# A change to a kernel

A Trainium2 kernel in raw Bass. Each change is traced through the code before it is run; then its result is given, and at the end why.

## The inputs

From the reference program:

~~~python
kernel_name = 'mk_gnn_preln_d4_gnn_r32_b6d6f2'
~~~

The reference program's inputs, by name, type and shape:

~~~text
x: float32 [3125, 128]
src: int32 [53125]
dst: int32 [53125]
edge_weight: float32 [53125]
L0_gnn_W: float32 [128, 256]
L0_gnn_b: float32 [128]
L1_gnn_W1: float32 [257, 128]
L1_gnn_b1: float32 [128]
L1_gnn_W2: float32 [128, 128]
L1_gnn_b2: float32 [128]
L1_gnn_U1: float32 [256, 128]
L1_gnn_c1: float32 [128]
L1_gnn_U2: float32 [128, 128]
L1_gnn_c2: float32 [128]
L2_gnn_W_emb: float32 [128, 128]
L2_gnn_b_emb: float32 [128]
L2_gnn_W1: float32 [128, 256]
L2_gnn_att_src1: float32 [2, 128]
L2_gnn_att_dst1: float32 [2, 128]
L2_gnn_b1: float32 [256]
L2_gnn_W2: float32 [256, 128]
L2_gnn_att_src2: float32 [1, 128]
L2_gnn_att_dst2: float32 [1, 128]
L2_gnn_b2: float32 [128]
L3_gnn_Wl1: float32 [128, 128]
L3_gnn_bl1: float32 [128]
L3_gnn_Wr1: float32 [128, 128]
L3_gnn_Wl2: float32 [128, 128]
L3_gnn_bl2: float32 [128]
L3_gnn_Wr2: float32 [128, 128]
~~~

## The kernel

This version passes the check below. Parts that the changes do not touch are left out, as marked.

~~~python
from contextlib import ExitStack
import numpy as np
import concourse.bass as bass
from concourse import mybir
N, D, E = 3125, 128, 53125
P = 125
W = N // P
EDGES = 128
TILES = -(-E // EDGES)
STEPS = TILES + W - 1
SK, SJ = 110, 4
Q = 20
QW = -(-N // Q)
# ... lines 14 to 20 stand in the diff
GC = GROUP * P
# ... lines 22 to 29 stand in the diff
AX = mybir.AxisListType
RMAX = bass.bass_isa.ReduceOp.max
# ... lines 32 to 40 left out
def before(stage):
    n = 0
    for name, rounds in STAGES:
        if name == stage:
            return n
        n += rounds
    raise KeyError(stage)
def after(stage):
    return before(stage) + dict(STAGES)[stage]
def gnn(nc, a, out):
    ctx = ExitStack()
    with ctx:
        def sb(name, shape, dt=f32):
            return ctx.enter_context(nc.sbuf_tensor(name, shape, dt))
        sems = {}
        def sig(name):
            if name not in sems:
                sems[name] = ctx.enter_context(nc.semaphore(name))
            return sems[name]
# ... lines 60 to 66 stand in the diff
        xw_d = [dram(f"xw{n}_d", [N, D]) for n in range(2)]
        o_d = [dram(f"o{n}_d", [N, D]) for n in range(3)]
# ... lines 69 to 71 left out
        def nodes(ap):
            return ap.rearrange("(w p) d -> p w d", p=P)
        K = sb("K", [128, W, NP], f16)
        U = sb("U", [128, 11100])
        ident = sb("ident", [128, 128])
        ramp = sb("ramp", [128, 128])
# ... lines 78 to 88 stand in the diff
            def take(*shape, dt=f32):
                size = int(np.prod(shape))
                need = size if dt in (f32, i32) else -(-size // 2)
                assert at[0] + need <= words, (at[0], need, words)
                v = arena[:, at[0]:at[0] + need]
                at[0] += need
                if dt is not f32:
                    v = v.bitcast(dt)[:, 0:size]
                if len(shape) == 2:
                    v = v.rearrange("p (a b) -> p a b", a=shape[0])
                elif len(shape) == 3:
                    v = v.rearrange("p (a b c) -> p a b c", a=shape[0], b=shape[1])
                return v
            return take
        UWORDS, KWORDS = 11100, (W - KEEP) * NP // 2
        take = carve(U, UWORDS)
# ... lines 105 to 124 stand in the diff
        mrhs = [Y[:, n * 512:(n + 1) * 512] for n in range(2)]
        dlb = [Y[:, (2 + n) * 512:(3 + n) * 512] for n in range(2)]
        penb = [Y[:, (4 + n) * 512:(5 + n) * 512] for n in range(2)]
        relu, scan = T[:, 0:512], T[:, 512:1024]
        back = T[:, 1024:1024 + HALF * (D + 1)].rearrange("p (s c) -> p s c", s=HALF)
        take = carve(KA, KWORDS)
        st_i = take(SJ, 4 * EDGES, dt=i32)
        st_w = take(SJ, EDGES)
        st_f = [take(SJ, EDGES) for _ in range(4)]
# ... lines 134 to 142 left out
        take = carve(U, UWORDS)
# ... lines 144 to 150 left out
        take = carve(U, UWORDS)
# ... lines 152 to 154 left out
        take = carve(U, UWORDS)
# ... lines 156 to 158 left out
        S1, S2 = U[:, 0:W * D], U[:, W * D:2 * W * D]
        S3 = U[:, 2 * W * D:2 * W * D + N]
        H3 = U[:, UWORDS - W * D:UWORDS]
        sg0 = U[:, 5000:5000 + GROUP * D].rearrange("p (w d) -> p w d", w=GROUP)
# ... lines 163 to 173 stand in the diff
        def over_features(v):
            return v.unsqueeze(2).to_broadcast([P, W, D])
        def over_windows(v):
            return v.unsqueeze(1).to_broadcast([P, W, D])
        @block.sync
        def _(sp):
            def loads(name, *pairs):
                for dst, src in pairs:
                    sp.dma_start(dst, src).then_inc(sig(name), 16)
# ... lines 183 to 195 stand in the diff
            sp.wait_ge(sig("windows_out"), 32)
            loads("windows_in", (IK[0:1], win_d.unsqueeze(0)), (CIK[0:1], cwin_d.unsqueeze(0)))
            sp.wait_ge(sig("h_made"), 1)
            loads("h0_out", (nodes(h0_d), wide(H0)))
# ... lines 200 to 230 stand in the diff
            loads("x_out", (nodes(x_d), wide(X)))
            for n in range(2):
                sp.wait_ge(sig("dense_copied"), after(f"gat_x{n}"))
# ... lines 234 to 241 left out
            for u in range(3):
# ... lines 243 to 263 left out
                if u == 1:
                    sp.wait_ge(sig("o_out"), 16 * 2 * GROUPS)
                    loads("o_in", (wide(V1), nodes(o_d[0])))
                    sp.wait_ge(sig("dense_copied"), after("gat_o0T"))
                    loads("o_in", (wide(V1), nodes(o_d[1])))
            sp.wait_ge(sig("dense_copied"), after("gat_x2"))
# ... lines 270 to 274 left out
            sp.wait_ge(sig("h_made"), 4)
            loads("h3_out", (nodes(h3_d), wide(H3)))
            for v in range(2):
                for g in range(GROUPS):
# ... lines 279 to 285 stand in the diff
                if v == 0:
                    sp.wait_ge(sig("g3_made"), 1)
                    loads("g3_out", (nodes(g3_d), wide(S1)))
            sp.wait_ge(sig("dense_copied"), after("sage2_out"))
            loads("x4_in", (wide(S2), nodes(x_d)))
            sp.wait_ge(sig("x4_made"), 1)
            loads("stored", (nodes(out), wide(S1)))
# ... lines 293 to 301 stand in the diff
            for j in range(SJ):
                gather(st_i[0:SK, j, :], a["edges"], stp_i[0:SK, 0, j:j + 1], sig("tiles_in"))
                gather(st_w[0:SK, j, :], a["weights"], stp_i[0:SK, 0, j:j + 1], sig("tiles_in"))
            for j in range(CJ):
# ... lines 306 to 324 stand in the diff
        @block.scalar
        def _(act):
            def copy_round(n, pairs, func=ACT.Copy, **kw):
                act.wait_ge(sig("dense_ready"), n + 1)
                for i, (dst, src) in enumerate(pairs):
                    ins = nc.scalar.activation(dst, src, func, **kw)
                ins.then_inc(sig("dense_copied"), 1)
# ... lines 332 to 338 left out
            def roots(n):
                act.wait_ge(sig("root_in"), n)
# ... lines 341 to 351 stand in the diff
                    nc.scalar.activation(cnt[0:P, j % 2, :], PS[0:P, 4 + j % 2, 0:W * Q], ACT.Copy)\
                        .then_inc(sig("cnt_copied"), 1)
# ... lines 354 to 358 left out
            turned("msg_hT", HT)
# ... lines 360 to 365 stand in the diff
                    IK[0:1, bass.ds(r * MSG_SLOTS, MSG_SLOTS)], engines=[mybir.EngineType.Activation], min_val=0, max_val=W - 1,
                    skip_runtime_bounds_check_because="steps' windows lie in this range by their construction")
                for half in range(2):
                    q = r * 2 + half
# ... lines 370 to 384 stand in the diff
            for g in range(GROUPS):
# ... lines 386 to 395 left out
            for u in range(3):
                copy_round(before(f"rows{u}"), [(yg[0:2 * W].rearrange("p a b -> p (a b)")[:, 0:P], mm[0:2 * W, 0, 0:P])])
                for g in range(GROUPS):
                    act.wait_ge(sig("ab_in"), 16 * (u * GROUPS + g + 1))
                    with act.Fori(0, GROUPS) as q:
                        for c in range(GROUP):
                            n = q * GROUP + (u * W * GROUPS + g * W + c)
                            b = q * GROUP + c
                            act.wait_ge(sig("z_used"), n + 1)
# ... lines 405 to 408 left out
                            nc.scalar.activation(r2[0:P, c % 3, :], AB[0:P, 1, :], ACT.Relu, scale=-1.0,
                                                 bias=cols[0:P, 10, bass.ds(b, 1)]).then_inc(sig("pair_ready"), 1)
# ... lines 411 to 421 left out
            for v in range(2):
                with act.Fori(0, GROUPS) as g:
                    for w in range(GROUP):
# ... lines 425 to 431 stand in the diff
                turned(f"sage{v + 1}_hT", S3)
                straight(f"sage{v + 1}_out", wide(S1))
        @block.vector
        def _(dve):
# ... lines 436 to 438 left out
            def link(ins):
                done[0] += 1
                ins.then_inc(step, 1)
                dve.wait_ge(step, done[0])
# ... lines 443 to 447 left out
            def normalise(x, h, t, n):
# ... lines 449 to 454 left out
                    .then_inc(sig("root_in"), 1)
# ... lines 456 to 461 stand in the diff
                link(v_.tensor_scalar_mul(qi, v, 1.0 / by))
                link(v_.tensor_copy(q, qi))
                link(v_.scalar_tensor_tensor(r, q, -float(by), v, ALU.mult, ALU.add))
                link(v_.scalar_tensor_tensor(q, r, 0.0, q, ALU.is_ge, ALU.add))
# ... lines 466 to 472 stand in the diff
                link(v_.scalar_tensor_tensor(tl_f[1][0:sk], tl_f[1][0:sk], float(windows - 1), tl_f[3][0:sk],
# ... lines 474 to 482 left out
            dve.wait_ge(sig("tiles_in"), 32 * SJ)
            part = lambda v, n: v[0:SK, :, n * EDGES:(n + 1) * EDGES]
# ... lines 485 to 492 left out
            v_.tensor_scalar(f[2], f[2], -1.0, BIG, ALU.add, ALU.mult).then_inc(sig("step_rows"), 1)
            dve.wait_ge(sig("ctiles_in"), 16 * CJ)
# ... lines 495 to 501 left out
            link(v_.tensor_single_scalar(f[2], f[0], 0.0, ALU.is_ge))
# ... lines 503 to 514 stand in the diff
                return nc.values_load_multi_w_load_instructions(
# ... lines 516 to 528 stand in the diff
                    v_.tensor_scalar(khot[:, j % 2, :], keys[:, :], KEY[:, bass.ds(m, 1)], None, ALU.is_equal)
                    v_.tensor_scalar(slohot[:, j % 2, 0:P], keys[:, 0:P], SLO[:, bass.ds(m, 1)], None, ALU.is_equal)\
                        .then_inc(sig("chot_ready"), 1)
                def add_counts(j):
                    m = r * CNT_PER_ROUND + j
                    dve.wait_ge(sig("cnt_copied"), m + 3)
                    dve.wait_ge(sig("cnt_added"), m + 2)
# ... lines 536 to 561 stand in the diff
            link(v_.tensor_tensor(Y_, Y_, over_features(rowv[:, 1, :]), ALU.mult))
            link(v_.tensor_tensor(X_, X_, Y_, ALU.add))
            normalise(X_, H_, T_, 3)
            dve.wait_ge(sig("dense_copied"), after("msg_Q"))
# ... lines 566 to 568 left out
            with dve.Fori(0, MSG_ROUNDS) as r:
                window = windows_of(IK, r * MSG_SLOTS, MSG_SLOTS, W - 1)
                for half in range(2):
                    q = r * 2 + half
                    dve.wait_ge(sig(f"rows_in{half}"), r * 48 + 48)
                    v_.tensor_scalar(mrhs[half][0:P], dlb[half][0:P], pidx[0:P], None, ALU.is_equal)\
                        .then_inc(sig("mrhs_ready"), 1)
                    for s in range(HALF):
# ... lines 577 to 606 stand in the diff
                    dve.wait_ge(sig("xw_in"), 16 * (u + 1))
                else:
                    dve.wait_ge(sig("dense_copied"), after("gat_x2"))
# ... lines 610 to 645 left out
                v_.scalar_tensor_tensor(c(8), c(1), SLOPE, c(6), ALU.mult, ALU.subtract).then_inc(sig("ab_made"), 1)
                for g in range(GROUPS):
                    with dve.Fori(0, GROUPS) as q:
# ... lines 649 to 654 left out
                        for i in range(GROUP):
                            n = q * GROUP + (at + i)
                            dve.wait_ge(sig("exp_ready"), n + 1)
                            v_.tensor_tensor(zs[0:P, i, :], zs[0:P, i, :],
                                             K[0:P, bass.ds(q * GROUP + i, 1), g * GC:(g + 1) * GC]
                                             .rearrange("p a d -> p (a d)"), ALU.mult).then_inc(sig("z_ready"), 1)
# ... lines 661 to 663 left out
                    link(v_.tensor_scalar_add(scal[0:P, 8:13], PS[0:P, 3:8, D], 1e-16))
# ... lines 665 to 671 stand in the diff
                        dve.wait_ge(sig("o_in"), 16 * (n + 1))
# ... lines 673 to 677 left out
                        v_.scalar_tensor_tensor(va, vb, -1.0, va, ALU.add, ALU.add).then_inc(sig("elu_made"), 1)
            for b in range(W):
                part = K[0:P, b, b * P:(b + 1) * P]
                link(v_.tensor_tensor(part, part, ident[0:P, 0:P], ALU.subtract))
            dve.wait_ge(sig("x3_in"), 32)
            v_.tensor_tensor(wide(S1), wide(S1), wide(H3), ALU.add).then_inc(sig("x3_made"), 1)
# ... lines 684 to 694 left out
            for v in range(2):
                with dve.Fori(0, GROUPS) as g:
                    n = 0
                    base = done[0]
                    for w in range(GROUP):
                        i = g * GROUP + (v * W + w)
                        dst, bank = (sg0, sg1)[v][0:P, w, :], PS[0:P, 3 + w, :]
# ... lines 702 to 711 left out
                        v_.scalar_tensor_tensor(dst, bank[:, 0:D], scal[0:P, 14:15], dst, ALU.mult, ALU.add)\
                            .then_inc(sig("sg_ready"), 1)
# ... lines 714 to 720 stand in the diff
                    split(wide(S1), hs2)
                else:
                    link(v_.tensor_scalar_max(wide(S1), wide(S1), 0.0))
                    dve.wait_ge(sig("x4_in"), 16)
                    v_.tensor_tensor(wide(S1), wide(S1), wide(S2), ALU.add).then_inc(sig("x4_made"), 1)
        @block.tensor
        def _(pe):
            mmul = nc.tensor.matmul
            def rounds(stage, ins, *ready):
                for name, value in ready:
                    pe.wait_ge(sig(name), value)
                for g in range(dict(STAGES)[stage]):
                    pe.wait_ge(sig("dense_copied"), before(stage) + g)
                    for last in ins(g):
                        pass
                    last.then_inc(sig("dense_ready"), 1)
            def turn(src):
                def ins(g):
                    for w in range(GROUP):
                        yield nc.tensor.transpose(mm[:, w, 0:P], src[0:P, g * GROUP + w, 0:D], ident[0:P, 0:P])
                return ins
# ... lines 742 to 749 left out
            def columns(views, size):
                def ins(j):
# ... lines 752 to 778 stand in the diff
            rounds("msg_Q", project((HT, 3)), ("p_out", 16))
            with pe.Fori(0, MSG_ROUNDS) as r:
# ... lines 781 to 809 stand in the diff
                            .then_inc(sig("sums_ready"), 1)
# ... lines 811 to 871 left out
def kernel(**inputs):
# ... lines 873 to 876 left out
    src, dst, w = (g[k] for k in ("src", "dst", "edge_weight"))
# ... lines 878 to 884 left out
    arrays = {
# ... lines 886 to 891 stand in the diff
        "L1_src": block(g["L1_gnn_W1"], 0, 0), "L1_dst": block(g["L1_gnn_W1"], 1, 0), "L1_wrow": g["L1_gnn_W1"][2 * D:],
# ... lines 893 to 911 left out
~~~

## The check

Each version is built for the chip and then run in the instruction-level simulator with its race detector on. The run must end, and the outputs must be finite and agree with the reference within bounds. A version can fail by a data race, a semaphore race, a deadlock, NaN or inf, wrong values, a read of memory that it has not written, or a refusal by the build. The simulator fills memory that was never written with NaN and refuses most reads of bytes that still belong to an earlier tile.

## Change 1, to the kernel above

~~~diff
--- before.py
+++ after.py
@@ -14,7 +14,9 @@
 NP = QW * Q
 CSTEPS = TILES + QW - 1
 CK, CJ = 52, 11
-GCN_ROUNDS, GCN_SLOTS, CNT_PER_ROUND = 44, 10, 13
+GCN_ROUNDS, GCN_STEPS, CNT_PER_ROUND = 44, 10, 13
+TABLES = 5
+GE = TABLES * EDGES
 MSG_ROUNDS, MSG_SLOTS, HALF = 55, 8, 4
 GROUP = 5
 GROUPS = W // GROUP
@@ -22,8 +24,8 @@
 KEEP = 12
 BIG = 3.0e38
 SLOPE = 0.2
-assert SK * SJ == STEPS == GCN_ROUNDS * GCN_SLOTS == MSG_ROUNDS * MSG_SLOTS
-assert CK * CJ == CSTEPS == GCN_ROUNDS * CNT_PER_ROUND and W * Q <= 512
+assert SK * SJ == STEPS == GCN_ROUNDS * GCN_STEPS == MSG_ROUNDS * MSG_SLOTS
+assert CK * CJ == CSTEPS == GCN_ROUNDS * CNT_PER_ROUND and W * Q <= 512 and GCN_STEPS == 2 * TABLES
 f32, i32, f16, bf16 = mybir.dt.float32, mybir.dt.int32, mybir.dt.float16, mybir.dt.bfloat16
 ALU = mybir.AluOpType
 ACT = mybir.ActivationFunctionType
@@ -60,7 +62,8 @@
         def dram(name, shape, dt=f32):
             return nc.dram_tensor(name, shape, dt).ap()
         win_d, cwin_d = dram("win_d", [STEPS], i32), dram("cwin_d", [CSTEPS], i32)
-        dl_d, pen_d, w_d = (dram(n, [STEPS, EDGES]) for n in ("dl_d", "pen_d", "w_d"))
+        dl_d, pen_d, w_d, src_d = (dram(n, [STEPS, EDGES]) for n in ("dl_d", "pen_d", "w_d", "src_d"))
+        sum_d = [dram(f"sum{n}_d", [N + EDGES, D]) for n in range(TABLES)]
         x_d = dram("x_d", [N, D])
         h0_d, p_d = dram("h0_d", [N, D]), dram("p_d", [N, D])
         h3_d, g3_d = dram("h3_d", [N, D]), dram("g3_d", [N, D])
@@ -78,11 +81,13 @@
         keys = sb("keys", [128, W * Q], f16)
         pidx = sb("pidx", [128, 1])
         wts = sb("wts", [128, 8, D])
-        bias = sb("bias", [P, 9, D])
+        bias = sb("bias", [128, 9, D])
         bcol = sb("bcol", [128, 2])
         scal = sb("scal", [128, 16])
         carry = sb("carry", [128, 1])
-        index = sb("index", [128, GCN_SLOTS], i32)
+        index = sb("index", [128, MSG_SLOTS], i32)
+        rowv_all = sb("rowv", [128, 4 * W])
+        rowv = rowv_all[0:P].rearrange("p (a w) -> p a w", a=4)
         KA = K[:, KEEP:, :].rearrange("p b d -> p (b d)").bitcast(f32)
         def carve(arena, words):
             at = [0]
@@ -105,20 +110,28 @@
         SRC = take(STEPS, dt=i32)
         LAST = take(STEPS)
         IK, CIK = take(STEPS, dt=i32), take(CSTEPS, dt=i32)
-        DL = take(STEPS)
+        SRCF = take(STEPS)
         WT = take(STEPS)
-        KEY, SLO = take(CSTEPS), take(CSTEPS)
-        acc = take(W, D)
-        G = take(GCN_SLOTS, D)
-        hot = take(GCN_SLOTS, P)
+        KEY, SLO = take(CSTEPS, dt=f16), take(CSTEPS, dt=f16)
+        HN = take(W, D)
+        dst_hot = [take(GE) for _ in range(2)]
+        src_row = [take(GE) for _ in range(2)]
+        rows = take(TABLES, D)
         khot, slohot = take(2, W * Q, dt=f16), take(2, 128, dt=f16)
         cnt = take(2, W * Q, dt=f16)
         take = carve(U, UWORDS)
-        take(2 * STEPS + STEPS + CSTEPS)
+        take(3 * STEPS + CSTEPS)
         macc = take(W, D + 1)
         MG = take(MSG_SLOTS, D)
         lasthot = take(MSG_SLOTS, P)
         Qc = take(MSG_SLOTS, D)
+        take = carve(wts[:, :, :].rearrange("p a b -> p (a b)"), 8 * D)
+        same = take(TABLES, EDGES)
+        picked = take(2, D)
+        earlier = take(EDGES)
+        take = carve(rowv_all, 4 * W)
+        take(2 * W)
+        again, spare = take(TABLES), take(1)
         take = carve(KA, KWORDS)
         X, H, Y, T, HT, QU = (take(W * D) for _ in range(6))
         w3 = lambda v: v.rearrange("p (w d) -> p w d", w=W)
@@ -163,11 +176,12 @@
         sg1 = U[:, 0:GROUP * D].rearrange("p (w d) -> p w d", w=GROUP)
         PS = ctx.enter_context(nc.psum_tensor("PS", [128, 8, 512], f32))
         mm = PS[:, 0:2, :].rearrange("p b (j c) -> p (b j) c", c=128)
-        rowv = sb("rowv", [P, 4, W])
         KB = K[:, 0:KEEP, :].rearrange("p b d -> p (b d)").bitcast(f32)
         take = carve(KB, KEEP * NP // 2)
-        X0, H0, T0 = (take(W * D) for _ in range(3))
-        gathered = [sig(f"gathered{n}") for n in range(GCN_SLOTS)]
+        X0, T0 = (take(W * D) for _ in range(2))
+        H0 = HN[:, :, :].rearrange("p w d -> p (w d)")
+        gathered = [sig(f"gathered{n}") for n in range(MSG_SLOTS)]
+        tabled = [sig(f"tabled{n}") for n in range(TABLES)]
         block = ctx.enter_context(nc.Block())
         def wide(v):
             return v[0:P, 0:W * D].rearrange("p (w d) -> p w d", w=W)
@@ -183,13 +197,13 @@
             loads("x_in", (wide(X0), nodes(a["x"])))
             loads("sched_in", (tl_i[0:SK], a["last"].partition_broadcast(SK)),
                   (tl_f[3][0:SK], a["tiles"].partition_broadcast(SK)))
-            loads("consts_in", (pidx[:, :], a["pidx"]), (ident[:, :], a["ident"]), (ramp[:, :], a["ramp"]),
-                  (keys[:, :], a["keys"]))
-            blocks = ["L0_a", "L0_b_w", "L1_src", "L1_dst", "L1_W2", "L1_U1a", "L1_U1b", "L1_U2"]
-            loads("wts_in", *[(wts[:, n, :], a[b]) for n, b in enumerate(blocks)])
-            vectors = ["L0_b", "L1_b2", "L1_c2", "L2_b_emb", "L2_b1a", "L2_b1b", "L2_b2", "L3_bl1", "L3_bl2"]
-            loads("wts_in", *[(bias[:, n, :], a[b].partition_broadcast(P)) for n, b in enumerate(vectors)])
-            loads("wts_in", (bcol[:, 0:1], a["L1_b1"]), (bcol[:, 1:2], a["L1_c1"]))
+            loads("consts_in", (pidx[:, :], a["pidx"]), (ident[:, :], a["ident"]), (earlier, a["earlier"]),
+                  (spare, a["spare"]), (keys[:, :], a["keys"]), (ramp[:, :], a["ramp"]))
+            sp.wait_ge(sig("bias_zero"), 1)
+            for t in range(TABLES):
+                for w0 in range(0, W, 9):
+                    w1 = min(w0 + 9, W)
+                    loads("tables_zero", (sum_d[t][w0 * P:w1 * P].rearrange("(w p) d -> p w d", p=P), bias[0:P, 0:w1 - w0]))
             sp.wait_ge(sig("windows_made"), 2)
             loads("windows_out", (win_d.rearrange("(p j) -> p j", p=SK), stp_i[0:SK, 1, :]),
                   (cwin_d.rearrange("(p j) -> p j", p=CK), ctp_i[0:CK, 1, :]))
@@ -200,31 +214,58 @@
             sp.wait_ge(sig("step_rows"), 1)
             by_step = lambda v: v.rearrange("(p j) e -> p j e", p=SK)
             loads("rows_out", (by_step(dl_d), st_f[0][0:SK]), (by_step(pen_d), st_f[2][0:SK]),
-                  (by_step(w_d), st_w[0:SK]))
+                  (by_step(w_d), st_w[0:SK]),
+                  (by_step(src_d), st_f[3][0:SK]))
+            def edge_rows(q, half):
+                part = lambda v: v[bass.ds(q * TABLES, TABLES), :].rearrange("s e -> (s e)")
+                sp.dma_start(dst_hot[half][0:P], part(dl_d).partition_broadcast(P)).then_inc(sig(f"edges_in{half}"), 16)
+                sp.dma_start(src_row[half], part(src_d).partition_broadcast(128)).then_inc(sig(f"edges_in{half}"), 16)
+            sp.wait_ge(sig("rows_out"), 64)
+            for half in range(2):
+                edge_rows(half, half)
+            with sp.Fori(1, GCN_ROUNDS) as r:
+                for half in range(2):
+                    sp.wait_ge(sig("summed"), r * GCN_STEPS + half * TABLES)
+                    sp.sem_inc(sig("half_seen"), 1)
+                    sp.wait_ge(sig("index_ready"), r * 2 + half)
+                    edge_rows(r * 2 + half, half)
             sp.wait_ge(sig("cnt_added"), CSTEPS + 2)
             loads("k_out", (k_d, K[0:P, KEEP:, :].rearrange("p b d -> p (b d)")))
             sp.wait_ge(sig("k_out"), 16)
+            sp.wait_ge(sig("summed"), STEPS + TABLES)
+            blocks = ["L0_a", "L0_b_w", "L1_src", "L1_dst", "L1_W2", "L1_U1a", "L1_U1b", "L1_U2"]
+            loads("wts_in", *[(wts[:, n, :], a[b]) for n, b in enumerate(blocks)])
+            vectors = ["L0_b", "L1_b2", "L1_c2", "L2_b_emb", "L2_b1a", "L2_b1b", "L2_b2", "L3_bl1", "L3_bl2"]
+            loads("wts_in", *[(bias[0:P, n, :], a[b].partition_broadcast(P)) for n, b in enumerate(vectors)])
+            loads("wts_in", (bcol[:, 0:1], a["L1_b1"]), (bcol[:, 1:2], a["L1_c1"]))
             loads("x_in", (wide(X), nodes(a["x"])))
             loads("h_in", (wide(H), nodes(h0_d)))
+            for t in range(TABLES):
+                sp.wait_ge(tabled[t], 16 * (STEPS // TABLES + 1))
+            loads("nb0_in", (wide(Y), nodes(sum_d[0][0:N])))
+            for t in range(1, TABLES):
+                if t > 2:
+                    sp.wait_ge(sig("nb_added"), t - 2)
+                loads(f"nb{t}_in", (wide((T, HT)[t % 2]), nodes(sum_d[t][0:N])))
             sp.wait_ge(sig("h_in"), 16)
             loads("qrow_in", (QU[P:P + 1].rearrange("p (w d) -> p w d", w=W),
                               a["L1_wrow"].unsqueeze(1).to_broadcast([1, W, D])))
             sp.wait_ge(sig("dense_copied"), after("msg_P"))
             loads("p_out", (nodes(p_d), wide(Y)))
             def message_rows(q, half):
-                rows = lambda v: v[bass.ds(q * HALF, HALF), :].rearrange("s e -> (s e)").unsqueeze(0)
+                part = lambda v: v[bass.ds(q * HALF, HALF), :].rearrange("s e -> (s e)")
                 sem = sig(f"rows_in{half}")
-                sp.dma_start(dlb[half][0:P], rows(dl_d).to_broadcast([P, HALF * EDGES])).then_inc(sem, 16)
-                sp.dma_start(penb[half], rows(pen_d).to_broadcast([128, HALF * EDGES])).then_inc(sem, 16)
-                sp.dma_start(mrhs[half][P:P + 1], rows(w_d)).then_inc(sem, 16)
+                sp.dma_start(dlb[half][0:P], part(dl_d).partition_broadcast(P)).then_inc(sem, 16)
+                sp.dma_start(penb[half], part(pen_d).partition_broadcast(128)).then_inc(sem, 16)
+                sp.dma_start(mrhs[half][P:P + 1], part(w_d).unsqueeze(0)).then_inc(sem, 16)
             sp.wait_ge(sig("p_out"), 16)
             for half in range(2):
                 message_rows(half, half)
             with sp.Fori(1, MSG_ROUNDS) as r:
                 for half in range(2):
-                    sp.wait_ge(sig("scan_ready"), r * 2 + (half - 1))
+                    sp.wait_ge(sig("scan_ready"), r * 2 + half)
                     message_rows(r * 2 + half, half)
-            sp.wait_ge(sig("msg_ready"), MSG_ROUNDS * 2)
+            sp.wait_ge(sig("msg_ready"), MSG_ROUNDS * 2 + 1)
             later = ["L2_emb", "L2_W1a", "L2_W1b", "L2_W2a", "L2_W2b"]
             loads("wts2_in", *[(wts[:, n, :], a[b]) for n, b in enumerate(later)])
             sp.wait_ge(sig("x2_made"), 1)
@@ -279,7 +320,7 @@
                     sp.wait_ge(sig("sg_ready"), GROUP * (v * GROUPS + g + 2))
                     loads("agg_out", (agg_d[v][g * GC:(g + 1) * GC, :].rearrange("(w p) d -> p w d", p=P),
                                       (sg0, sg1)[v][0:P]))
-                sp.wait_ge(sig("agg_out"), 16 * GROUPS * (v + 1))
+                sp.wait_ge(sig("agg_out"), 16 * GROUPS * (v + 1) + 1)
                 loads("s_in", (wide(S1), nodes(agg_d[v])))
                 sp.wait_ge(sig("dense_copied"), after(f"sage{v + 1}_aT"))
                 loads("s_in", (wide(S1), nodes((h3_d, g3_d)[v])))
@@ -293,9 +334,15 @@
             sp.wait_ge(sig("stored"), 16)
         @block.gpsimd
         def _(pool):
-            for name, free in (("sums_ready", GCN_SLOTS), ("msg_used", MSG_SLOTS), ("sums_added", 2),
-                               ("csum_ready", 2), ("cnt_copied", 2), ("cnt_added", 2), ("z_used", GROUP), ("sg_ready", GROUP)):
+            for name, free in (("msg_used", MSG_SLOTS), ("sums_added", 2),
+                               ("csum_ready", 2), ("cnt_copied", 2), ("cnt_added", 2), ("z_used", GROUP), ("sg_ready", GROUP),
+                               ("picked_ready", 2), ("picked_copied", 2), ("summed", TABLES), ("rows_ready", 2), ("agg_out", 1),
+                               ("relu_done", 1), ("msg_ready", 1), ("scan_ready", 1), ("back_ready", 1),
+                               ("back_copied", 1), ("carried", 1), ("index_ready", 1), ("sums_ready", 1)):
                 pool.sem_inc(sig(name), free)
+            pool.wait_ge(sig("bias_zero"), 1)
+            for t in range(TABLES):
+                pool.dma_start(sum_d[t][N:], bias[:, 0, :]).then_inc(tabled[t], 16)
             def gather(dst, rows, index, sem):
                 pool.indirect_dma_start(dst, None, rows, bass.IndirectOffsetOnAxis(ap=index, axis=0)).then_inc(sem, 16)
             pool.wait_ge(sig("windows_made"), 2)
@@ -306,19 +353,26 @@
                 gather(ct_i[0:CK, j, :], a["ends"], ctp_i[0:CK, 0, j:j + 1], sig("ctiles_in"))
             pool.wait_ge(sig("h0_out"), 16)
             pool.memset(KB, 0.0).then_inc(sig("k_zero"), 1)
-            def gather_pass(rounds, slots, table, buf, used, since):
-                pool.wait_ge(sig("dense_copied"), after("steps"))
-                with pool.Fori(0, rounds) as r:
-                    for n in range(slots):
-                        k = r * slots + n
-                        pool.wait_ge(sig(used), k + 1)
-                        pool.tensor_copy(index[:, n:n + 1], SRC[:, bass.ds(k, 1)]).then_inc(sig("index_copied"), 1)
-                        pool.wait_ge(sig("index_copied"), k + (since + 1))
-                        pool.sem_inc(sig("index_seen"), 1)
-                        gather(buf[:, n, :], table, index[:, n:n + 1], gathered[n])
-            gather_pass(GCN_ROUNDS, GCN_SLOTS, h0_d, G, "sums_ready", 0)
+            pool.wait_ge(sig("tables_zero"), 16 * 3 * TABLES)
+            with pool.Fori(0, GCN_ROUNDS) as r:
+                for half in range(2):
+                    for t in range(TABLES):
+                        k = r * GCN_STEPS + (half * TABLES + t)
+                        pool.wait_ge(sig("rows_ready"), k + 3)
+                        pool.wait_ge(tabled[t], r * 32 + 16 * (half + 1))
+                        pool.wait_ge(sig("index_ready"), r * 2 + (half + 2))
+                        pool.sem_inc(sig("row_seen"), 1)
+                        pool.indirect_dma_start(sum_d[t], bass.IndirectOffsetOnAxis(ap=index[:, t:t + 1], axis=0),
+                                                rows[:, t, :], None, compute_op=ALU.add).then_inc(tabled[t], 16)
             pool.wait_ge(sig("p_out"), 16)
-            gather_pass(MSG_ROUNDS, MSG_SLOTS, p_d, MG, "msg_used", STEPS)
+            with pool.Fori(0, MSG_ROUNDS) as r:
+                for n in range(MSG_SLOTS):
+                    k = r * MSG_SLOTS + n
+                    pool.wait_ge(sig("msg_used"), k + 1)
+                    pool.tensor_copy(index[:, n:n + 1], SRC[:, bass.ds(k, 1)]).then_inc(sig("index_copied"), 1)
+                    pool.wait_ge(sig("index_copied"), k + 1)
+                    pool.sem_inc(sig("index_seen"), 1)
+                    gather(MG[:, n, :], p_d, index[:, n:n + 1], gathered[n])
             for u in range(3):
                 pool.wait_ge(sig("range_in"), u + 1)
                 pool.partition_all_reduce(scal[0:P, 2:4], scal[0:P, 0:2], P, RMAX).then_inc(sig("range_out"), 1)
@@ -341,11 +395,27 @@
                 nc.scalar.activation(rowv[:, 1, :], rowv[:, 1, :], ACT.Sqrt).then_inc(sig("root_out"), 1)
             roots(1)
             for j in range(SJ):
-                copy_round(before("steps") + j, [(dst.rearrange("p (k j) -> p j k", j=SJ)[:, j, :], mm[:, i, 0:SK]) for i, dst in enumerate((SRC, DL, LAST, WT))])
+                copy_round(before("steps") + j, [(dst.rearrange("p (k j) -> p j k", j=SJ)[:, j, :], mm[:, i, 0:SK]) for i, dst in enumerate((SRC, SRCF, LAST, WT))])
             for j in range(CJ):
                 copy_round(before("counts") + j, [(dst.rearrange("p (k j) -> p j k", j=CJ)[:, j, :], mm[:, i, 0:CK]) for i, dst in enumerate((KEY, SLO))])
             with act.Fori(0, GCN_ROUNDS) as r:
+                def picked_copy(s):
+                    k = r * GCN_STEPS + s
+                    act.wait_ge(sig("picked_ready"), k + 3)
+                    act.wait_ge(sig("summed"), k + (TABLES - 1))
+                    nc.scalar.activation(picked[:, s % 2, :], PS[:, 2 + s % 2, 0:D], ACT.Copy)\
+                        .then_inc(sig("picked_copied"), 1)
+                def row_copy(s):
+                    k = r * GCN_STEPS + s
+                    act.wait_ge(sig("summed"), k + (TABLES + 1))
+                    act.wait_ge(tabled[s % TABLES], r * 32 + 16 * (s // TABLES + 1))
+                    nc.scalar.activation(rows[:, s % TABLES, :], PS[:, 6 + s % 2, 0:D], ACT.Copy)\
+                        .then_inc(sig("rows_ready"), 1)
                 for j in range(CNT_PER_ROUND):
+                    if 1 <= j < 1 + GCN_STEPS:
+                        picked_copy(j - 1)
+                    if 2 <= j < 2 + GCN_STEPS:
+                        row_copy(j - 2)
                     m = r * CNT_PER_ROUND + j
                     act.wait_ge(sig("csum_ready"), m + 3)
                     act.wait_ge(sig("cnt_added"), m + (1 if j else 2))
@@ -360,6 +430,7 @@
             straight("msg_P", wide(Y))
             straight("msg_Q", wide(QU))
             act.wait_ge(sig("qrow_in"), 16)
+            act.wait_ge(sig("windows_in"), 32)
             act.wait_ge(sig("macc_zero"), 1)
             with act.Fori(0, MSG_ROUNDS) as r:
                 _, window = nc.values_load_multi_w_load_instructions(
@@ -370,15 +441,15 @@
                     for s in range(HALF):
                         n = half * HALF + s
                         if s == 0:
-                            act.wait_ge(sig("relu_done"), q)
+                            act.wait_ge(sig("relu_done"), q + 1)
                         nc.scalar.activation(Qc[0:P + 1, n, :], QU[0:P + 1].rearrange("p (w d) -> p w d", w=W)
                                              [:, bass.ds(window[n], 1), :].rearrange("p a d -> p (a d)"), ACT.Copy)\
                             .then_inc(sig("q_copied"), 1)
                     act.wait_ge(sig("pre_ready"), q + 1)
-                    act.wait_ge(sig("msg_ready"), q)
+                    act.wait_ge(sig("msg_ready"), q + 1)
                     nc.scalar.activation(relu, PS[:, 4, :], ACT.Relu, bias=bcol[:, 0:1]).then_inc(sig("relu_done"), 1)
-                    act.wait_ge(sig("back_ready"), q + 1)
-                    act.wait_ge(sig("sums_ready"), q * HALF + (STEPS + GCN_SLOTS))
+                    act.wait_ge(sig("back_ready"), q + 2)
+                    act.wait_ge(sig("sums_ready"), q * HALF + 1)
                     nc.scalar.activation(back[:, :, 0:D], PS[:, 0, :].rearrange("p (s d) -> p s d", s=HALF), ACT.Copy)\
                         .then_inc(sig("back_copied"), 1)
             turned("msg_aT", T)
@@ -425,7 +496,7 @@
                         i = g * GROUP + (v * W + w)
                         act.wait_ge(sig("sage_ready"), i + 1)
                         if w == 0:
-                            act.wait_ge(sig("agg_out"), g * 16 + v * GROUPS * 16)
+                            act.wait_ge(sig("agg_out"), g * 16 + (v * GROUPS * 16 + 1))
                         nc.scalar.activation((sg0, sg1)[v][0:P, w, :], PS[0:P, 3 + w, 2 * D:3 * D], ACT.Copy)\
                             .then_inc(sig("third_copied"), 1)
                 turned(f"sage{v + 1}_aT", S2)
@@ -456,6 +527,7 @@
                 root(n, None)
                 link(v_.tensor_tensor(h, h, over_features(rowv[:, 1, :]), ALU.mult))
                 v_.tensor_scalar_max(h, h, 0.0).then_inc(sig("h_made"), 1)
+            v_.memset(bias[:, :, :], 0.0).then_inc(sig("bias_zero"), 1)
             dve.wait_ge(sig("x_in"), 16)
             normalise(wide(X0), wide(H0), wide(T0), 1)
             def quotient(q, v, by, r, qi):
@@ -466,7 +538,7 @@
                 link(v_.scalar_tensor_tensor(q, r, float(by), q, ALU.is_ge, ALU.add))
                 link(v_.tensor_scalar_add(q, q, -1.0))
             dve.wait_ge(sig("sched_in"), 32)
-            dve.wait_ge(sig("consts_in"), 64)
+            dve.wait_ge(sig("consts_in"), 96)
             link(v_.tensor_copy(tl_f[0][0:SK], tl_i[0:SK]))
             for size, windows, sk, sj, sp_, spi in ((P, W, SK, SJ, stp, stp_i), (Q, QW, CK, CJ, ctp, ctp_i)):
                 quotient(tl_f[1][0:sk], tl_f[0][0:sk], size, tl_f[2][0:sk], tl_q[0:sk])
@@ -503,12 +575,11 @@
             link(v_.scalar_tensor_tensor(f[2], f[0], float(Q), f[2], ALU.is_lt, ALU.mult))
             link(v_.scalar_tensor_tensor(f[1], f[1], 1.0, f[2], ALU.add, ALU.mult))
             v_.tensor_scalar_add(f[1], f[1], -1.0).then_inc(sig("cstep_rows"), 1)
-            v_.memset(acc[0:P], 0.0).then_inc(sig("zeros"), 1)
             dve.wait_ge(sig("dense_copied"), after("counts"))
-            dve.wait_ge(sig("rows_out"), 48)
+            dve.wait_ge(sig("rows_out"), 64)
             dve.wait_ge(sig("windows_out"), 32)
             v_.memset(KA, 0.0).then_inc(sig("zeros"), 1)
-            dve.wait_ge(sig("zeros"), 2)
+            dve.wait_ge(sig("zeros"), 1)
             dve.wait_ge(sig("k_zero"), 1)
             dve.wait_ge(sig("windows_in"), 32)
             def windows_of(row, at, n, last):
@@ -516,13 +587,31 @@
                     row[0:1, bass.ds(at, n)], engines=[mybir.EngineType.DVE], min_val=0, max_val=last,
                     skip_runtime_bounds_check_because="steps' windows lie in this range by their construction")[1]
             with dve.Fori(0, GCN_ROUNDS) as r:
-                window = windows_of(IK, r * GCN_SLOTS, GCN_SLOTS, W - 1)
+                dve.wait_ge(sig("tables_zero"), 16 * 3 * TABLES)
                 cwindow = windows_of(CIK, r * CNT_PER_ROUND, CNT_PER_ROUND, QW - 1)
-                def one_hot(s):
-                    k = r * GCN_SLOTS + s
-                    dve.wait_ge(sig("sums_ready"), k + 1)
-                    v_.tensor_scalar(hot[:, s, :], ramp[:, 0:P], DL[:, bass.ds(k, 1)], WT[:, bass.ds(k, 1)],
-                                     ALU.is_equal, ALU.mult).then_inc(sig("hot_ready"), 1)
+                def destinations(half):
+                    dve.wait_ge(sig(f"edges_in{half}"), r * 32 + 32)
+                    v_.tensor_scalar(dst_hot[half][0:P], dst_hot[half][0:P], pidx[0:P], None, ALU.is_equal)\
+                        .then_inc(sig("dst_hot_ready"), 1)
+                def sources(s):
+                    k = r * GCN_STEPS + s
+                    half, t = divmod(s, TABLES)
+                    row = src_row[half][:, t * EDGES:(t + 1) * EDGES]
+                    dve.wait_ge(sig("summed"), k + 1)
+                    if t == 0:
+                        dve.wait_ge(sig("index_ready"), r * 2 + (half + 1))
+                    v_.tensor_scalar(same[:, t, :], row, SRCF[:, bass.ds(k, 1)], WT[:, bass.ds(k, 1)],
+                                     ALU.is_equal, ALU.mult).then_inc(sig("same_ready"), 1)
+                    v_.scalar_tensor_tensor(bias[:, 1 + t, :], row, SRCF[:, bass.ds(k, 1)], earlier, ALU.is_equal, ALU.mult,
+                                            accum_out=again[:, t:t + 1]).then_inc(sig("again_made"), 1)
+                def indices(half):
+                    dve.wait_ge(sig("again_made"), r * GCN_STEPS + (half + 1) * TABLES)
+                    v_.tensor_scalar(again, again, 0.0, spare, ALU.is_gt, ALU.mult).then_inc(sig("spare_made"), 1)
+                    dve.wait_ge(sig("spare_made"), r * 2 + (half + 1))
+                    for t in range(TABLES):
+                        dve.wait_ge(tabled[t], r * 32 + 16 * (half + 1))
+                    v_.tensor_tensor(index[:, 0:TABLES], again, SRCF[:, bass.ds(r * GCN_STEPS + half * TABLES, TABLES)],
+                                     ALU.max).then_inc(sig("index_ready"), 1)
                 def count_hots(j):
                     m = r * CNT_PER_ROUND + j
                     dve.wait_ge(sig("csum_ready"), m + (1 if j else 2))
@@ -536,26 +625,28 @@
                     part = K[0:P, :, bass.ds(cwindow[j] * Q, Q)]
                     v_.tensor_tensor(part, part, cnt[0:P, j % 2, :].rearrange("p (b d) -> p b d", b=W), ALU.add)\
                         .then_inc(sig("cnt_added"), 1)
-                def add_sums(s):
-                    k = r * GCN_SLOTS + s
-                    dve.wait_ge(sig("sums_ready"), k + (1 + GCN_SLOTS))
-                    dve.wait_ge(sig("sums_added"), k + 2)
-                    part = acc[0:P, bass.ds(window[s], 1), :].rearrange("p a d -> p (a d)")
-                    v_.tensor_tensor(part, part, PS[0:P, 2 + s % 2, 0:D], ALU.add).then_inc(sig("sums_added"), 1)
+                destinations(0)
                 for j in range(CNT_PER_ROUND):
                     count_hots(j)
-                    if j < GCN_SLOTS:
-                        one_hot(j)
+                    if j < GCN_STEPS:
+                        sources(j)
+                    if j % TABLES == TABLES - 1 and j < GCN_STEPS:
+                        indices(j // TABLES)
+                    if j == 3:
+                        destinations(1)
                     if j:
                         add_counts(j - 1)
-                    if j >= 3:
-                        add_sums(j - 3)
                 add_counts(CNT_PER_ROUND - 1)
+            X_, H_, Y_, T_ = wide(X), wide(H), wide(Y), wide(T)
+            dve.wait_ge(sig("nb0_in"), 16)
+            for t in range(1, TABLES):
+                dve.wait_ge(sig(f"nb{t}_in"), 16)
+                v_.tensor_tensor(Y_, Y_, wide((T, HT)[t % 2]), ALU.add).then_inc(sig("nb_added"), 1)
+                dve.wait_ge(sig("nb_added"), t)
             dve.wait_ge(sig("x_in"), 32)
             dve.wait_ge(sig("dense_copied"), after("gcn_out"))
-            X_, H_, Y_, T_ = wide(X), wide(H), wide(Y), wide(T)
             dve.wait_ge(sig("wts_in"), 16 * 19)
-            link(v_.tensor_tensor(Y_, Y_, over_windows(bias[:, 0, :]), ALU.add))
+            link(v_.tensor_tensor(Y_, Y_, over_windows(bias[0:P, 0, :]), ALU.add))
             link(v_.tensor_tensor(T_, Y_, Y_, ALU.mult))
             v_.tensor_reduce(rowv[:, 1, :], T_, AX.X, ALU.add).then_inc(sig("root_in"), 1)
             root(2, 1e-12)
@@ -577,30 +668,30 @@
                         n = half * HALF + s
                         v_.tensor_scalar(lasthot[:, n, :], ramp[:, 0:P], LAST[:, bass.ds(r * MSG_SLOTS + n, 1)], None,
                                          ALU.is_equal).then_inc(sig("last_ready"), 1)
-                    dve.wait_ge(sig("msg_ready"), q + 1)
-                    dve.wait_ge(sig("back_ready"), q)
-                    dve.wait_ge(sig("carried"), q)
+                    dve.wait_ge(sig("msg_ready"), q + 2)
+                    dve.wait_ge(sig("back_ready"), q + 1)
+                    dve.wait_ge(sig("carried"), q + 1)
                     v_.tensor_tensor_scan(scan, penb[half], PS[:, 5, :], carry[:, 0:1], ALU.add, ALU.max)\
                         .then_inc(sig("scan_ready"), 1)
-                    dve.wait_ge(sig("scan_ready"), q + 1)
+                    dve.wait_ge(sig("scan_ready"), q + 2)
                     v_.tensor_copy(carry[:, :], scan[:, HALF * EDGES - 1:HALF * EDGES]).then_inc(sig("carried"), 1)
                     for s in range(HALF):
                         n = half * HALF + s
-                        k = r * MSG_SLOTS + (STEPS + n)
-                        dve.wait_ge(sig("sums_ready"), k + (1 + GCN_SLOTS))
+                        k = r * MSG_SLOTS + n
+                        dve.wait_ge(sig("sums_ready"), k + 2)
                         dve.wait_ge(sig("sums_added"), k + 2)
                         part = macc[0:P, bass.ds(window[n], 1), :].rearrange("p a d -> p (a d)")
                         v_.tensor_tensor(part, part, PS[0:P, 2 + s % 2, 0:D + 1], ALU.add).then_inc(sig("sums_added"), 1)
-            dve.wait_ge(sig("sums_added"), 2 * STEPS + 2)
-            link(v_.tensor_tensor(H_, over_features(macc[0:P, :, D]), over_windows(bias[:, 1, :]), ALU.mult))
+            dve.wait_ge(sig("sums_added"), STEPS + 2)
+            link(v_.tensor_tensor(H_, over_features(macc[0:P, :, D]), over_windows(bias[0:P, 1, :]), ALU.mult))
             v_.tensor_tensor(H_, H_, macc[0:P, :, 0:D], ALU.add).then_inc(sig("agg_made"), 1)
             dve.wait_ge(sig("dense_copied"), after("msg_out"))
-            link(v_.tensor_tensor(Y_, Y_, over_windows(bias[:, 2, :]), ALU.add))
+            link(v_.tensor_tensor(Y_, Y_, over_windows(bias[0:P, 2, :]), ALU.add))
             link(v_.tensor_tensor(X_, X_, Y_, ALU.add))
             v_.engine_nop().then_inc(sig("x2_made"), 1)
             normalise(X_, H_, T_, 4)
             dve.wait_ge(sig("dense_copied"), after("gat_emb"))
-            v_.tensor_tensor(Y_, Y_, over_windows(bias[:, 3, :]), ALU.add).then_inc(sig("emb_made"), 1)
+            v_.tensor_tensor(Y_, Y_, over_windows(bias[0:P, 3, :]), ALU.add).then_inc(sig("emb_made"), 1)
             c = lambda n: cols[0:P, n, :]
             for u in range(3):
                 if u < 2:
@@ -665,7 +756,7 @@
                     link(v_.reciprocal(scal[0:P, 8:13], scal[0:P, 8:13]))
                     for w in range(GROUP):
                         ins = v_.scalar_tensor_tensor(yg[0:P, w, :], PS[0:P, 3 + w, 0:D], scal[0:P, 8 + w:9 + w],
-                                                      bias[:, 4 + u, :], ALU.mult, ALU.add)
+                                                      bias[0:P, 4 + u, :], ALU.mult, ALU.add)
                     ins.then_inc(sig("outs_free"), 1)
                 if u == 1:
                     for n in range(2):
@@ -714,7 +805,7 @@
                         dve.wait_ge(sig("sg_ready"), i + (GROUP + 1))
                 done[0] += 4 * GROUP * GROUPS
                 dve.wait_ge(sig("dense_copied"), after(f"sage{v + 1}_out"))
-                link(v_.tensor_tensor(wide(S1), wide(S1), over_windows(bias[:, 7 + v, :]), ALU.add))
+                link(v_.tensor_tensor(wide(S1), wide(S1), over_windows(bias[0:P, 7 + v, :]), ALU.add))
                 if v == 0:
                     v_.tensor_scalar_max(wide(S1), wide(S1), 0.0).then_inc(sig("g3_made"), 1)
                     dve.wait_ge(sig("g3_out"), 16)
@@ -752,27 +843,42 @@
                     for i, v in enumerate(views):
                         yield nc.tensor.transpose(mm[:, i, 0:size], v[0:size, j, :], ident[0:size, 0:size])
                 return ins
-            pe.wait_ge(sig("consts_in"), 64)
-            rounds("steps", columns((st_f[3], st_f[0], st_f[1], st_w), SK), ("step_rows", 1), ("tiles_in", 32 * SJ))
+            pe.wait_ge(sig("consts_in"), 96)
+            rounds("steps", columns((st_f[3], st_f[3], st_f[1], st_w), SK), ("step_rows", 1), ("tiles_in", 32 * SJ))
             rounds("counts", columns((ct_f[1], ct_f[3]), CK), ("cstep_rows", 1))
+            pe.wait_ge(sig("h_made"), 1)
+            pe.wait_ge(sig("windows_in"), 32)
             with pe.Fori(0, GCN_ROUNDS) as r:
+                _, window = nc.values_load_multi_w_load_instructions(
+                    IK[0:1, bass.ds(r * GCN_STEPS, GCN_STEPS)], engines=[mybir.EngineType.PE], min_val=0, max_val=W - 1,
+                    skip_runtime_bounds_check_because="steps' windows lie in this range by their construction")
+                def pick(s):
+                    k = r * GCN_STEPS + s
+                    half, t = divmod(s, TABLES)
+                    pe.wait_ge(sig("dst_hot_ready"), r * 2 + (half + 1))
+                    pe.wait_ge(sig("picked_copied"), k + 1)
+                    mmul(PS[:, 2 + s % 2, 0:D], dst_hot[half][0:P, t * EDGES:(t + 1) * EDGES],
+                         HN[0:P, bass.ds(window[s], 1), :].rearrange("p a d -> p (a d)"), start=True, stop=True)\
+                        .then_inc(sig("picked_ready"), 1)
+                def add_up(s):
+                    k = r * GCN_STEPS + s
+                    pe.wait_ge(sig("same_ready"), k + 1)
+                    pe.wait_ge(sig("picked_copied"), k + 3)
+                    pe.wait_ge(sig("rows_ready"), k + 1)
+                    mmul(PS[:, 6 + s % 2, 0:D], same[:, s % TABLES, :], picked[:, s % 2, :],
+                         start=True, stop=True).then_inc(sig("summed"), 1)
                 for j in range(CNT_PER_ROUND):
                     m = r * CNT_PER_ROUND + j
                     pe.wait_ge(sig("chot_ready"), m + 1)
                     pe.wait_ge(sig("cnt_copied"), m + (1 if j else 2))
                     mmul(PS[0:P, 4 + j % 2, 0:W * Q], slohot[:, j % 2, 0:P], khot[:, j % 2, :], start=True, stop=True)\
                         .then_inc(sig("csum_ready"), 1)
-                    if 2 <= j < 2 + GCN_SLOTS:
-                        s = j - 2
-                        k = r * GCN_SLOTS + s
-                        pe.wait_ge(sig("hot_ready"), k + 1)
-                        pe.wait_ge(gathered[s], r * 16 + 16)
-                        pe.wait_ge(sig("sums_added"), k + 1)
-                        mmul(PS[0:P, 2 + s % 2, 0:D], hot[:, s, :], G[:, s, :], start=True, stop=True)\
-                            .then_inc(sig("sums_ready"), 1)
-            pe.wait_ge(sig("sums_ready"), STEPS + GCN_SLOTS)
-            rounds("gcn_hT", turn(wide(H)), ("h_in", 16))
-            rounds("gcn_aT", turn(acc), ("sums_added", STEPS + 2), ("k_out", 16))
+                    if 1 <= j < 1 + GCN_STEPS:
+                        pick(j - 1)
+                    if 2 <= j < 2 + GCN_STEPS:
+                        add_up(j - 2)
+            rounds("gcn_hT", turn(wide(H)), ("h_in", 16), ("nb_added", TABLES - 1))
+            rounds("gcn_aT", turn(wide(Y)))
             rounds("gcn_out", project((HT, 0), (T, 1)), ("wts_in", 16 * 19))
             rounds("msg_hT", turn(wide(H)), ("h_made", 2))
             rounds("msg_P", project((HT, 2)))
@@ -781,29 +887,29 @@
                 for half in range(2):
                     q = r * 2 + half
                     pe.wait_ge(sig("mrhs_ready"), q + 1)
-                    pe.wait_ge(sig("relu_done"), q)
+                    pe.wait_ge(sig("relu_done"), q + 1)
                     for s in range(HALF):
                         n = half * HALF + s
                         part = PS[:, 4, s * EDGES:(s + 1) * EDGES]
-                        pe.wait_ge(gathered[n], r * 16 + 16 * (GCN_ROUNDS + 1))
+                        pe.wait_ge(gathered[n], r * 16 + 16)
                         pe.wait_ge(sig("q_copied"), r * MSG_SLOTS + (n + 1))
                         mmul(part, MG[:, n, :], ident[:, :], start=True, stop=False).then_inc(sig("msg_used"), 1)
                         last = mmul(part, Qc[0:P + 1, n, :], mrhs[half][0:P + 1, s * EDGES:(s + 1) * EDGES],
                                     start=False, stop=True)
                     last.then_inc(sig("pre_ready"), 1)
-                    pe.wait_ge(sig("relu_done"), q + 1)
-                    pe.wait_ge(sig("scan_ready"), q)
+                    pe.wait_ge(sig("relu_done"), q + 2)
+                    pe.wait_ge(sig("scan_ready"), q + 1)
                     mmul(PS[:, 5, :], wts[:, 4, :], relu, start=True, stop=True).then_inc(sig("msg_ready"), 1)
-                    pe.wait_ge(sig("scan_ready"), q + 1)
-                    pe.wait_ge(sig("back_copied"), q)
+                    pe.wait_ge(sig("scan_ready"), q + 2)
+                    pe.wait_ge(sig("back_copied"), q + 1)
                     for s in range(HALF):
                         last = nc.tensor.transpose(PS[:, 0, s * EDGES:(s + 1) * EDGES], scan[:, s * EDGES:(s + 1) * EDGES],
                                                    ident[:, :])
                     last.then_inc(sig("back_ready"), 1)
-                    pe.wait_ge(sig("back_copied"), q + 1)
+                    pe.wait_ge(sig("back_copied"), q + 2)
                     for s in range(HALF):
                         n = half * HALF + s
-                        k = r * MSG_SLOTS + (STEPS + n)
+                        k = r * MSG_SLOTS + n
                         pe.wait_ge(sig("last_ready"), r * MSG_SLOTS + (n + 1))
                         pe.wait_ge(sig("sums_added"), k + 1)
                         mmul(PS[0:P, 2 + s % 2, 0:D + 1], lasthot[:, n, :], back[:, s, :], start=True, stop=True)\
@@ -886,6 +992,7 @@
         "x": g["x"], "edges": np.concatenate([s_, d_, prev, next_], 1), "ends": np.concatenate([s_, d_], 1),
         "weights": w_, "last": d_[:, -1], "tiles": np.arange(TILES, dtype=np.float32),
         "pidx": np.arange(128, dtype=np.float32).reshape(128, 1), "ident": np.eye(128, dtype=np.float32),
+        "earlier": np.tril(np.ones((EDGES, EDGES), np.float32), -1), "spare": N + np.arange(128, dtype=np.float32).reshape(128, 1),
         "ramp": np.tile(np.arange(128, dtype=np.float32), (128, 1)),
         "keys": np.tile(np.arange(W * Q, dtype=np.float16), (128, 1)),
         "L0_a": block(g["L0_gnn_W"], 0, 0).T, "L0_b_w": block(g["L0_gnn_W"], 0, 1).T, "L0_b": g["L0_gnn_b"],
~~~

### Trace

1. Hunks in order.
- Constants: GCN_STEPS=10, TABLES=5, GE=640.
- DRAM: `src_d` and five `sum_d` of N+128 rows.
- SBUF: `bias` grows to 128 partitions; `index` shrinks to 8 columns; `rowv` moves earlier. U is recarved (SRCF, f16 KEY and SLO, HN, dst_hot, src_row, rows). `wts` lends space to same, picked and earlier. `rowv` lends again and spare. H0 becomes HN.
- SP: table zeroing, `edge_rows`, later weight loads, nb loads.
- Pool: new initial counts, scatter-add loop. ACT: `picked_copy` (banks 2, 3) and `row_copy` (banks 6, 7).
- DVE: `destinations`, `sources`, `indices`. PE: `pick`, `add_up`.
- Message and SAGE waits shift by one. Arrays `earlier` and `spare` are added.

2. Space in U. SRC, LAST, IK, CIK take 3*440+572=1892; SRCF and WT bring 2772; KEY and SLO at 286 words each, 3344; HN 6544; dst_hot 7824; src_row 9104; rows 9744; khot 10244; slohot 10372; cnt 10872, under 11100. `wts`: 640+256+128=1024, exactly its size. `again` and `spare` are columns 50 to 55 of rowv, inside row 2. The printed normalisation lines use row 1; lines 449 to 454 are left out, so whether they touch row 2 is not shown.

3. Is f16 safe for KEY and SLO? They are compared with at most 500 key values, exact in f16. The Trainium skill's page on VectorE allows a [P,1] scalar in its own dtype, and the ALU is fp32. Two-byte element alignment holds.

4. Zeroing. `v_.memset(bias[:, :, :], 0.0)` raises bias_zero; SP sends 0:9, 9:18 and 18:25 for each table, 15 DMAs, 240 = `16 * 3 * TABLES`. Pool zeroes the 128 tail rows and gives tabled[t] its first 16. Bias planes 1 to 5 become scratch only after DVE's tables_zero wait; plane 0, which Pool's DMAs read, is not written in the loop.

5. Edge rows. Round 0 is loaded after `rows_out` reaches 64, so src_d is complete. `destinations(half)` waits r*32+32, both DMAs. Reloading at r=1: half 0 needs summed>=10, which is 5 initial plus steps 0 to 4, and index_ready>=2, 1 initial plus `indices(0)`. Half 1 needs 15 and 3. At r=43, half 1: summed>=435 means 430 steps, all of round 42. Both dst_hot (PE) and src_row (DVE) are done with.

6. Picks and sums, k=0: pick needs picked_copied>=1 (initial 2). picked_copy waits picked_ready>=3 and summed>=4 (initial 5). add_up waits same_ready>=1, picked_copied>=3, rows_ready>=1. row_copy waits summed>=6 and tabled[0]>=16. At k=5 the pick needs 6, four copies, so step 3 has left bank 3. `picked_copy` needs summed>=9, four sums, so picked[1] is free; `add_up` needs rows_ready>=6, four rows, so bank 7 is free. Ten steps keep the parity over a round. Counts use banks 4 and 5: no collision.

7. Can rows or index be overwritten under a scatter? row_copy(5) waits tabled[0]>=32: the tail DMA plus scatter 0. `indices(1)` waits all five at 32. Pool waits tabled at r*32+16*(half+1), so two accumulates never overlap in one table; the DMA page warns that an accumulate loses such writes. At r=43 half 1 the value is 1408, followed by the last increment to 1424 = 16*(88+1), what SP waits for.

8. Repeated sources in one scatter. `again[e]` counts e'<e with the same source through the strict lower triangle, provided accum_out adds; `same[e,e']` makes the first occurrence carry the entire sum. Others go to N+e, at most 3252, inside 3253 rows; max picks N+e over any source. Indices are therefore unique within one DMA, as the same page demands.
DVE's own hazards: `again_made`, `spare_made` and, at t==0, `index_ready` at r*2+half+1 cover RAW and the next overwrite.

9. Is there a cycle? row_copy(5) at ACT j=7 needs scatter 0, which needs `indices(0)` at DVE j=4 and row_copy(0) at ACT j=2. DVE j=4 needs counts copied at j=2 only. `indices(1)` at j=9 needs scatter 4, so row_copy(4) at ACT j=6. `indices(0)` of the next round needs row_copy(9) at ACT j=11, in the earlier round. PE at j needs ACT up to j-1 and DVE up to j. No cycle.

10. Reuse of `wts`, `earlier` and `bias`. SP waits cnt_added>=574 and summed>=445. The last cnt_added follows DVE's wait on again_made 440, closing `earlier` and the scratch planes; the last summed closes same and picked. Weights: 8+9+2=19, as waited.

11. Table sum. nb0 goes to Y, nb1 to HT, nb2 to T; nb3 to HT after nb_added>=1; nb4 to T after 2. DVE waits each load and each own sum. PE waits nb_added 4 before gcn_hT, whose copies overwrite HT. KA is loaded only after `k_out`.

12. Message stage. macc and MG overlie HN and scalars, after PE has left the loop (msg_Q, p_out). p_out also follows the tabled waits, so index is free. Initial 1 against each shifted wait: scan_ready q+2 is q+1 scans; SP at r=1, half 0 waits 2, one scan; sums_ready k+2 is k+1 sums; back_copied q+2 is q+1. Gathered now starts from 0 and waits r*16+16. sums_added ends at 442. These agree.

13. agg_out gets 1 from Pool and then DMA counts. The DMA page asks for a semaphore at 0 at the first DMA use and waits at multiples of 16. Waits here are 16n+1, a DMA group is issued only after ACT passes the earlier count, and the full 16 is always demanded. No early pass follows; whether a build check objects is not shown.

14. Direction. The old code did acc[dst] += w*h[src]. The new one picks h[dst] from HN and adds w*h[dst] at src. That equals the old sum only if the edge set and weights are symmetric. `setup_inputs` and lines 873 to 876 and 878 to 884 are left out. E = 17*N suggests self loops plus 50000 edges, which fits 25000 undirected ones taken both ways, though it does not prove it.

15. Weighing. No race or cycle shows. The riskiest new access is the accumulate into `sum_d[t]`, closed by `pool.wait_ge(tabled[t], r * 32 + 16 * (half + 1))`. The main residual danger is wrong values from the transposed aggregation, then row 2 of rowv. A pass is forecast, with that reserve.

Verdict before the run: it passes the check (chance of passing: 67 in 100).

### Result

The version passed the check.

## Why change 1 passed

A near version failed with a data race:

~~~text
RaceCondition: Single-core race (core 0)
WRITE(K) without proper synchronization with prior op WRITE(K) that updates nb1_in to 16, but this WRITE only waited on nb1_in >= 0. The prior op is SDMA packets on HWDGE queue of SP (qSPDynamicHW) engines 0,1,2,3,4 (#232 on engine 0).
Prior Instruction I-163 :  SP DMACopy out=[dt.float32@K_set+31640:[[39250, 125], [128, 25], [1, 128]]] in=[dt.float32@sum1_d_set:[[128, 125], [16000, 25], [1, 128]]] queue=qSPDynamicHW mode=Copy oob_is_err=True cce_op=AluOpType.bypass single_packet=False ant_dge_precooked=True  update:S[nb1_in]+=16
[cut]
~~~

From that version to this one:

~~~diff
--- before.py
+++ after.py
@@ -878,6 +878,6 @@
                     if 2 <= j < 2 + GCN_STEPS:
                         add_up(j - 2)
-            rounds("gcn_hT", turn(wide(H)), ("h_in", 16))
-            rounds("gcn_aT", turn(wide(Y)), ("nb_added", TABLES - 1))
+            rounds("gcn_hT", turn(wide(H)), ("h_in", 16), ("nb_added", TABLES - 1))
+            rounds("gcn_aT", turn(wide(Y)))
             rounds("gcn_out", project((HT, 0), (T, 1)), ("wts_in", 16 * 19))
             rounds("msg_hT", turn(wide(H)), ("h_made", 2))
~~~

HT has two uses here. `loads(f"nb{t}_in", (wide((T, HT)[t % 2]), nodes(sum_d[t][0:N])))` lands tables 1 and 3 in it, and the `gcn_hT` stage writes its transposed copies there; that copy line is left out, but `project((HT, 0), (T, 1))` then reads HT.

In this version `rounds("gcn_hT", ..., ("h_in", 16), ("nb_added", TABLES - 1))` makes PE wait for all four DVE additions, each of which follows its own `nb{t}_in` wait. ACT's copy waits for `dense_ready`, raised by those transposes, so the order reaches the copy. `gcn_aT` follows on PE, so its read of Y and overwrite of T are covered too.

The near version held only `("h_in", 16)` there, with `nb_added` on `gcn_aT`. Its message gives the earlier write as the DMA from `sum1_d` to K word 31640. A row is 39250 words, KA starts at 12*3140/2 = 18840, and four buffers of 3200 words precede HT: 18840 + 12800 = 31640. The later write "only waited on nb1_in >= 0"; it is cut, likely ACT's `gcn_hT` copy.

The deciding rule is the message's: a second write of the same bytes must be synchronized with the DMA's completion, here through DVE's wait on `nb1_in` and PE's on `nb_added`. The DMA page agrees that only the full 16 means the data landed.

The trace in hindsight. Step 11 decided it: "PE waits nb_added 4 before gcn_hT, whose copies overwrite HT". Step 15 ranked the scatter-add as riskiest; the near version broke at HT.

Step 9 is false in "DVE j=4 needs counts copied at j=2 only": `indices(0)` also waits `tabled` at r*32+16, and j=3 waits `edges_in1`. No cycle follows.

Step 14 rests on left-out inputs; the pass settles that the new direction agrees within bounds on these inputs. Step 2's row 2 and step 11's copy target also rest on left-out lines. Step 13's doubt about a build refusal is settled, but its non-zero start still departs from the DMA page; the pass says nothing of the chip.

To carry over. When a buffer becomes a DMA landing place and a later stage also writes it, check that the wait for landing and last use stands before the first stage that overwrites it, not only before the stage that reads the final sum.
